# A change to a kernel

A Trainium2 kernel in raw Bass. Each change is traced through the code before it is run; then its result is given, and at the end why.

## The inputs

The reference program's inputs, by name, type and shape:

~~~text
x: float32 [8, 64, 512]
ctx_1024: float32 [8, 1601, 512]
mask_SxS2_ik0: int32 [64, 1601]
L0_xattn_Wq: float32 [512, 512]
L0_xattn_Wk: float32 [512, 512]
L0_xattn_Wv: float32 [512, 512]
L0_xattn_gru_wih: float32 [1536, 512]
L0_xattn_gru_whh: float32 [1536, 512]
L0_xattn_gru_bih: float32 [1536]
L0_xattn_gru_bhh: float32 [1536]
L0_xattn_slot_norm_w: float32 [512]
L0_xattn_input_norm_w: float32 [512]
L0_attn_ln_w: float32 [512]
L0_attn_ln_b: float32 [512]
L0_attn_A_log: float32 [512, 16]
L0_attn_B_mat: float32 [512, 16]
L0_attn_C_mat: float32 [512, 16]
L0_attn_D_vec: float32 [512]
L0_attn_out_w: float32 [512, 512]
L0_attn_out_b: float32 [512]
L0_attn_ln2_w: float32 [512]
L0_attn_ln2_b: float32 [512]
L0_attn_ffn1_w: float32 [2048, 512]
L0_attn_ffn1_b: float32 [2048]
L0_attn_ffn2_w: float32 [512, 2048]
L0_attn_ffn2_b: float32 [512]
L0_ffn_conv_w: float32 [512, 512, 3]
L0_ffn_conv_b: float32 [512]
L0_ffn_wqkv: float32 [1536, 512]
L0_ffn_bqkv: float32 [1536]
L0_ffn_wo: float32 [512, 512]
L0_ffn_bo: float32 [512]
L0_ffn_ln1_g: float32 [512]
L0_ffn_ln1_b: float32 [512]
L0_ffn_gate_w: float32 [512, 8]
L0_ffn_gate_b: float32 [8]
L0_ffn_w1: float32 [8, 512, 2048]
L0_ffn_b1: float32 [8, 2048]
L0_ffn_w2: float32 [8, 2048, 512]
L0_ffn_b2: float32 [8, 512]
L0_ffn_ln2_g: float32 [512]
L0_ffn_ln2_b: float32 [512]
L1_xattn_Wq: float32 [512, 512]
L1_xattn_bq: float32 [512]
L1_xattn_Wk: float32 [512, 512]
L1_xattn_bk: float32 [512]
L1_xattn_Wv: float32 [512, 512]
L1_xattn_bv: float32 [512]
L1_xattn_Wo: float32 [512, 512]
L1_xattn_bo: float32 [512]
L1_attn_Wq: float32 [512, 512]
L1_attn_bq: float32 [512]
L1_attn_Wk: float32 [512, 512]
L1_attn_bk: float32 [512]
L1_attn_Wv: float32 [512, 512]
L1_attn_bv: float32 [512]
L1_attn_Wo: float32 [512, 512]
L1_attn_bo: float32 [512]
L1_ffn_router_w: float32 [512, 8]
L1_ffn_w1: float32 [8, 512, 2048]
L1_ffn_w2: float32 [8, 2048, 512]
~~~

## The kernel

This version passes the check below. Parts that the changes do not touch are left out, as marked.

~~~python
import numpy as np
import concourse.bass as bass
from concourse import mybir
from contextlib import ExitStack, contextmanager
FP32, BF16, I32 = mybir.dt.float32, mybir.dt.bfloat16, mybir.dt.int32
FP32R = mybir.dt.float32r
ALU, ACT, AX = mybir.AluOpType, mybir.ActivationFunctionType, mybir.AxisListType
B, S, D = 8, 64, 512
T = B * S
P = 128
KC = D // P
M = 1601
MT = -(-M // P)
MP = MT * P
MLAST = M - (MT - 1) * P
HALF = [(0, 6), (6, MT - 6)]
H, HD = 16, 32
G = H // KC
# ... lines 19 to 22 left out
RING = 4
# ... lines 24 to 47 left out
SQ = ["ident", "ones_d", "ones", "causal0", "causal1", "earlier", "rot"]
class Marks:
    def __init__(self):
        self.at, self.per = {}, {}
class Steps:
# ... lines 53 to 60 left out
    def step(self, name=None, by=1):
        return self.load(self.own_key, name, by)
    def same(self, name, other=None):
        self.new.at[name] = self.new.at[other] if other else (self.own_key, self.count[self.own_key], self.inside)
    def done(self, name, back=0):
        key, n, loop = self.marks.at.get(name, (self.own_key, 1, None))
        per, reps = self.marks.per.get((loop, key), (0, 1))
        if loop is None:
            return self.sems[key], n
        if loop == self.inside:
            assert n - per * back >= 0, (name, n, per)
            return self.sems[key], n - per * back + self.i * per
        return self.sems[key], n + per * (reps - 1)
    def last(self, *names, back=0):
        last = {}
        for name in names:
            key, n, _ = self.marks.at.get(name, (self.own_key, 1, None))
            if n >= last.get(key, (0, None))[0]:
                last[key] = n, name
        return [self.done(name, back) for _, name in last.values()]
    def ahead(self, name, key, loop):
        self.new.at[name] = (key, self.count[key], loop)
    def own(self):
        n = self.count.get(self.own_key, 0)
        if self.inside is not None:
            n = n + self.i * self.marks.per.get((self.inside, self.own_key), (0, 1))[0]
        return self.sems[self.own_key], n
    @contextmanager
    def loop(self, eng, name, reps):
        before = dict(self.count)
# ... lines 91 to 104 left out
def build(nc, marks, new, t, stages=(1, 2, 3, 4, 5, 6)):
    ctx = ExitStack()
    with ctx:
        address = {}
        def sb(name, shape, dt=FP32):
            address[name] = nc.sbuf_base
            return ctx.enter_context(nc.sbuf_tensor(name, shape, dt))
        def part(name, of, k=0, n=D):
            return nc.alloc_sbuf_tensor_at(name, [P, KC, n], FP32R, offset=address[of] + round(4 * k * KC * D))
        X = sb("X", [P, KC, T])
        TS = [sb(f"T{k}", [P, KC, T]) for k in range(6)]
        ring = [sb(f"ring{s}", [P, KC, D]) for s in range(RING)]
        RA, RB, RC = (sb(n, [P, MT * D]) for n in ("RA", "RB", "RC"))
        n0 = HALF[0][1]
        CT = [RA[:, 0:KC * n0 * P].rearrange("p (c m) -> p c m", c=KC),
              RA[:, KC * n0 * P:KC * MP].rearrange("p (c m) -> p c m", c=KC)]
        CN = [RB[:, 0:n0 * D].rearrange("p (m d) -> p m d", d=D),
              RB[:, n0 * D:MT * D].rearrange("p (m d) -> p m d", d=D)]
        RA4 = [RA[:, k * 2048:(k + 1) * 2048].rearrange("p (c m) -> p c m", c=KC) for k in range(3)]
        RB4 = [RB[:, k * 2048:(k + 1) * 2048].rearrange("p (c m) -> p c m", c=KC) for k in range(3)]
        RC4 = [RC[:, k * 2048:(k + 1) * 2048].rearrange("p (c m) -> p c m", c=KC) for k in range(3)]
        sq = sb("sq", [P, len(SQ), P])
        causal = sq[:, SQ.index("causal0"):SQ.index("causal0") + 2, :].rearrange("p a (b k) -> p (a b) k", k=S)
        C = {n: sq[:, k, :] for k, n in enumerate(SQ)}
        vec = sb("vec", [P, NVEC])
        rows = sb("rows", [P, NROW])
        gw = sb("gw", [P, 2 * KC * E_ + HD - E_])
        kconv = sb("kconv", [P, KC, S])
        RN = sb("RN", [P, B, MT])
        bsum = sb("bsum", [P, 12])
        inws = sb("inws", [P, 4])
        rstd = sb("rstd", [P, T])
        misc = sb("misc", [P, 512])
        unread = sb("unread", [P, 1])
        idb = sb("idb", [P, P], BF16)
        PR = sb("PR", [P, 2, MP])
        PTs = sb("PTs", [P, MT, P])
        maskneg = sb("maskneg", [P, MP], BF16)
        assert address["maskneg"] == address["PTs"] + 4 * MP
        ring_part = [part(f"W_part{s}", f"ring{s}") for s in range(RING)]
        WH = [part("W_high0", "RB", 2), part("W_high1", "RC", 2), part("W_high2", "RA", 2)]
        XH, XL = part("X_high", "T4"), part("X_low", "T5")
        HH = [part("H_high0", "RB", 0), part("H_high1", "RB", 1)]
        HL = [part("H_low0", "RC", 0), part("H_low1", "RC", 1)]
        CL = [part("C_low0", "RA", 0, n0 * P), part("C_low1", "RA", n0 * P / D, HALF[1][1] * P)]
        CH = [part("C_high0", "T4", 0, n0 * P), part("C_high1", "T0", 0, HALF[1][1] * P)]
        assert address["T5"] == address["T4"] + 4 * KC * T and address["T1"] == address["T0"] + 4 * KC * T
        GH = [part("G_high0", "RA", 0), part("G_high1", "RA", 1)]
        SLH, SLL = part("state_high", "RA", 2), part("state_low", "T1")
        SNH, SNL = part("update_high", "T5"), part("update_low", "PTs")
        SQ1 = nc.alloc_sbuf_tensor_at("squares1", [P, KC, T], FP32, offset=address["PTs"])
        unused3 = nc.alloc_sbuf_tensor_at("unused", [P, 3, D], BF16, offset=address["maskneg"])
# ... lines 157 to 159 left out
        QB = PR[:, 1, 0:KC * P].rearrange("p (c k) -> p c k", c=KC)
        PS = ctx.enter_context(nc.psum_tensor("PS", [P, 8, 512], FP32))
# ... lines 162 to 168 left out
        def bank(k, n=512):
            return PS[:, k, 0:n]
# ... lines 171 to 189 left out
        slot, before, place = {}, {}, 0
        last = [None] * RING
        for name, tile in order:
            if tile is None:
                place = -(-place // RING) * RING
# ... lines 195 to 229 left out
        bank_reader = {}
        def linear_pe(pe, at, tag, terms, banks, outs, after=(), chunks=None):
            for due in at.last(*after):
                pe.wait_ge(*due)
# ... lines 234 to 283 left out
        def norm_mean(pe, at, tag, x, after, k0=0):
# ... lines 285 to 294 left out
        def norm_scale(pe, at, tag, k0=0):
# ... lines 296 to 298 left out
        def turn_over(pe, at, n, k=7):
# ... lines 300 to 304 left out
        def norm_pe(pe, at, tag, x, after, n=10):
# ... lines 306 to 314 left out
        def norm_act(act, at, tag, eps, xc):
            act.activation(unread[:, :], C["ident"][:, 0:1], ACT.Sqrt).then_inc(*at.step())
# ... lines 317 to 320 left out
        def norm_centre(dve, at, tag, x, xc, k0=0):
# ... lines 322 to 329 left out
        def norm_apply(dve, at, tag, xc, y, w=None, b=None, k0=0):
# ... lines 331 to 342 left out
        def norm_dve(dve, at, tag, x, y, w=None, b=None, xc=None, k0=0):
# ... lines 344 to 353 left out
        A_ = PTs[:, :, :]
# ... lines 355 to 361 left out
        GRU = [("whh0", "r", 0, True, False), ("whh2", "gh", 4, True, True), ("wih0", "r", 0, False, True),
# ... lines 363 to 451 left out
        def s1_pe(pe, at):
# ... lines 453 to 488 left out
            for it in range(3):
                L = f"s1.{it}"
                def scores(b, h, between=None):
                    if h == 0:
                        pe.wait_ge(*at.done(f"{L}.qb.{b}"))
                    for u in (0, 1):
                        pe.wait_ge(*at.done(f"{L}.ct{h}.{u}.{b}"))
                    for j in (0, 1):
                        if j and between:
                            between()
                        pe.wait_ge(*at.done(bank_reader[2 * h + j]))
                        m = slice(*SCOLS[h][j])
                        for c in range(KC):
                            for u in (0, 1):
                                mm = pe.matmul(PS[u * S:(u + 1) * S, 2 * h + j, 0:m.stop - m.start], QP[:, c, u * S:(u + 1) * S],
                                               CT1[u][h][:, c, m], start=(c == 0), stop=(c == KC - 1))
                        bank_reader[2 * h + j] = f"{L}.S{h}.{b}.out"
                    mm.then_inc(*at.step(f"{L}.S{h}.{b}"))
                def transposes(b, h):
                    m0, mt = HALF[h]
                    pe.wait_ge(*at.done(f"{L}.S{h}.{b}.out"))
                    if it == 0 and b == 0:
                        pe.wait_ge(*at.done("s1.pad"))
                    for k in (4, 5):
                        if bank_reader.get(k):
                            pe.wait_ge(*at.done(bank_reader[k]))
                        bank_reader[k] = f"{L}.st{h}.{b}"
                    for j in range(mt):
                        mm = pe.transpose(PS[:, 4 + j // 4, j % 4 * P:(j % 4 + 1) * P], ss[:, (m0 + j) * P:(m0 + j + 1) * P], C["ident"])
                    mm.then_inc(*at.step(f"{L}.T{h}.{b}"))
# ... lines 519 to 564 left out
                def recurrent(k, between=None):
                    w, tag, banks, first, last = GRU[k]
# ... lines 567 to 628 left out
        def s1_act(act, at):
# ... lines 630 to 632 left out
            def merged_out(j, kcs):
                g = GATES[j]
                for kc in kcs:
# ... lines 636 to 640 left out
                    act.activation(SPARE[j][kc], bank(MBANK[j][kc]).rearrange("p (c k) -> p c k", c=KC), ACT.Copy,
                                   scale=v("in_w", kc)).then_inc(*at.step(f"s1.m{g}.{kc}.out"))
# ... lines 643 to 669 left out
            for it in range(3):
# ... lines 671 to 697 left out
                def exps(b, h):
                    m0, mt = HALF[h]
                    x = A_[:, m0:m0 + mt, :]
                    act.wait_ge(*at.done(f"{L}.sub{h}.{b}"))
                    act.activation(x, x, ACT.Exp).then_inc(*at.step(f"{L}.exp{h}.{b}"))
# ... lines 703 to 707 left out
                def high(k):
# ... lines 709 to 798 left out
        def s1_dve(dve, at):
# ... lines 800 to 804 left out
            def squares(b, h):
# ... lines 806 to 809 left out
                for m in range(m0, m0 + mt):
                    dve.wait_ge(*at.own())
                    dve.scalar_tensor_tensor(out=unused[2], in0=cn(1, m), scalar=1.0, in1=cn(1, m), op0=ALU.mult, op1=ALU.mult,
                                             accum_out=ssq[:, 1, m:m + 1]).then_inc(*at.step())
# ... lines 814 to 827 left out
            for it in range(3):
# ... lines 829 to 863 left out
                def weights(b, h):
                    m0, mt = HALF[h]
                    x, sm = A_[:, m0:m0 + mt, :], stat[2 + h]
# ... lines 867 to 884 left out
                def normalise(b):
                    dve.wait_ge(*at.done(f"{L}.den1.{b}"))
                    dve.tensor_scalar(rden, PS[:, 7, 0:1], 1e-6, None, ALU.add).then_inc(*at.step(f"{L}.rd.{b}"))
                    dve.wait_ge(*at.own())
                    dve.reciprocal(rden, rden).then_inc(*at.step())
                    dve.wait_ge(*at.own())
                    if b:
                        dve.wait_ge(*at.done(f"{L}.UT.{b - 1}"))
                    dve.tensor_scalar(UN, bank(6), rden, None, ALU.mult).then_inc(*at.step(f"{L}.un.{b}"))
                def low(k):
# ... lines 895 to 975 left out
        def expert_pe(pe, at, tag, w, ahead=None, between=None, turned={}):
# ... lines 977 to 1012 left out
        def expert_high(act, at, w, k, ahead=None):
# ... lines 1014 to 1023 left out
        def expert_act(act, at, tag, w, func, bias, raw, made, ahead=None, w_ahead=None, between=None):
# ... lines 1025 to 1048 left out
        def expert_dve(dve, at, tag, w, raw, made, between=None):
# ... lines 1050 to 1214 left out
        def attn_act(act, at, tag):
            def exps(bp):
                act.wait_ge(*at.done(f"{tag}.sub{bp}"))
                act.activation(raw5[bp % 2], raw5[bp % 2], ACT.Exp, scale=HD ** -0.5).then_inc(*at.step(f"{tag}.exp{bp}"))
# ... lines 1219 to 1228 left out
        def attn_dve(dve, at, tag, O, mask, values):
            def maxima(bp):
                x, m = raw5[bp % 2], peak[bp % 2]
                ps = PS[:, 0:G, 0:KC * S].rearrange("p a (g k) -> p a g k", k=S)
                dve.wait_ge(*at.done(f"{tag}.S{bp}"))
                if bp >= 2:
                    dve.wait_ge(*at.done(f"{tag}.p{bp - 2}"))
                if mask:
                    dve.tensor_tensor(x.rearrange("p (a g) k -> p a (g k)", a=G), PS[:, 0:G, 0:KC * S],
                                      causal.rearrange("p g k -> p (g k)").unsqueeze(1).broadcast_to([P, G, KC * S]), ALU.add).then_inc(*at.step(f"{tag}.raw{bp}"))
                    dve.wait_ge(*at.own())
                    dve.tensor_reduce(m, x, AX.X, ALU.max).then_inc(*at.step())
                    dve.wait_ge(*at.own())
                    dve.tensor_tensor(x, x, m.unsqueeze(2).broadcast_to([P, H, S]), ALU.subtract).then_inc(*at.step(f"{tag}.sub{bp}"))
                    return
                dve.tensor_reduce(m.rearrange("p (a g) -> p a g", a=G), ps, AX.X, ALU.max).then_inc(*at.step())
                dve.wait_ge(*at.own())
                dve.tensor_tensor(x.rearrange("p (a g) k -> p a g k", a=G), ps,
                                  m.rearrange("p (a g) -> p a g", a=G).unsqueeze(3).broadcast_to([P, G, KC, S]), ALU.subtract).then_inc(*at.step(f"{tag}.sub{bp}"))
                at.same(f"{tag}.raw{bp}", f"{tag}.sub{bp}")
            def normalise(bp):
                x, sm = raw5[bp % 2], sums[bp % 2]
                dve.wait_ge(*at.done(f"{tag}.exp{bp}"))
                dve.tensor_reduce(sm, x, AX.X, ALU.add).then_inc(*at.step())
                dve.wait_ge(*at.own())
                dve.reciprocal(sm, sm).then_inc(*at.step())
                dve.wait_ge(*at.own())
                if bp >= 2:
                    dve.wait_ge(*at.done(f"{tag}.T{bp - 2}.3"))
                else:
                    dve.wait_ge(*at.done(f"{tag}.zero{bp}"))
                for u in (0, 1):
                    r = slice(u * S, (u + 1) * S)
                    dve.tensor_tensor(probs[bp % 2][r, :, r], x[r, :, :], sm[r, :].unsqueeze(2).broadcast_to([S, H, S]), ALU.mult).then_inc(*at.step(f"{tag}.p{bp}"))
            def out(bp):
                dve.wait_ge(*at.done(f"{tag}.O{bp}"))
                dve.tensor_copy(O[:, :, bp * P:(bp + 1) * P], PS[:, 7, :].rearrange("p (g k) -> p g k", k=P)).then_inc(*at.step(f"{tag}.O{bp}.out"))
# ... lines 1266 to 1276 left out
        def values_pe(pe, at, tag, w, x, banks, tts=range(T // P)):
# ... lines 1278 to 1289 left out
        def values_dve(dve, at, tag, V, bias, banks, tts=range(T // P)):
# ... lines 1291 to 1345 left out
        def low_part(eng, at, w, high):
            eng.wait_ge(*at.done(w + ".high"))
            eng.tensor_tensor(ring_part[slot[w]][:, :, :], wt(w)[:, :, :], high[:, :, :].bitcast(FP32), ALU.subtract).then_inc(*at.step(w + ".low"))
        def inner(xp, c):
            return xp[:, c, :, 1:S + 1]
        def linear3_pe(pe, at, tag, w, banks):
            pe.wait_ge(*at.done(w + ".low"))
            for oc in range(KC):
                if bank_reader.get(banks[oc]):
                    pe.wait_ge(*at.done(bank_reader[banks[oc]]))
                for c in range(KC):
                    if oc == 0:
                        pe.wait_ge(*at.done(f"s3.x3.low{c}"))
# ... lines 1359 to 1362 left out
        def s3_pool(pool, at):
# ... lines 1364 to 1378 left out
            pool.dma_start(PB, gates_out.unsqueeze(0).broadcast_to([P, E_, T])).then_inc(*at.load("gates_spread", "s3.pb"))
            for i in range(1, E_):
                expert_low(pool, at, MOE(i), 0)
        def s3_pe(pe, at):
# ... lines 1383 to 1398 left out
            pe.wait_ge(*at.done("s3.conv0.low"))
            for c in range(KC):
                pe.wait_ge(*at.done(f"s3.xp.low{c}"))
# ... lines 1402 to 1404 left out
            for k in (1, 2):
                pe.wait_ge(*at.done(f"s3.conv{k}.low"))
# ... lines 1407 to 1417 left out
            for due in at.last(*(f"s3.q.{c}.out" for c in range(KC)), *(f"s3.k.{c}.out" for c in range(KC))):
                pe.wait_ge(*due)
# ... lines 1420 to 1440 left out
        def s3_act(act, at):
# ... lines 1442 to 1444 left out
            for c in range(KC):
                act.wait_ge(*at.done(f"s3.ln.done.{c}"))
                act.activation(inner(XPH, c), TS[0][:, c, :].rearrange("p (b s) -> p b s", b=B), ACT.Copy).then_inc(*at.step(f"s3.xp.high{c}"))
# ... lines 1448 to 1468 left out
        def s3_dve(dve, at):
            def padded_low(c):
                dve.wait_ge(*at.done(f"s3.xp.high{c}"))
                dve.tensor_tensor(inner(XPL, c), TS[0][:, c, :].rearrange("p (b s) -> p b s", b=B), inner(XPH, c).bitcast(FP32),
                                  ALU.subtract).then_inc(*at.step(f"s3.xp.low{c}"))
            norm_centre(dve, at, "s3.ln", X, TS[0])
            norm_inverse(dve, at, "s3.ln")
            dve.wait_ge(*at.done("s3.ln.scale"))
            for c in range(KC):
                dve.tensor_tensor(by_group(TS[0][:, c, :]), by_group(TS[0][:, c, :]), spread(4), ALU.mult).then_inc(*at.step(f"s3.ln.done.{c}"))
# ... lines 1479 to 1482 left out
            for c in range(KC):
                dve.wait_ge(*at.done(f"s3.cv.{c}.out"))
                dve.tensor_tensor(X3L[:, c, :], X3[:, c, :], X3H[:, c, :].bitcast(FP32), ALU.subtract).then_inc(*at.step(f"s3.x3.low{c}"))
# ... lines 1486 to 1498 left out
            for i in range(E_):
# ... lines 1500 to 1503 left out
                for c in range(KC):
                    dve.wait_ge(*at.done(f"{L}.y{c}"))
                    to = tmp if i else acc
                    dve.wait_ge(*at.own())
                    dve.scalar_tensor_tensor(out=to[:, c, :], in0=bank(4 + c), scalar=v("b2", 4 * i + c), in1=PB[:, i, :],
                                             op0=ALU.add, op1=ALU.mult).then_inc(*at.step(f"{L}.y{c}.out"))
# ... lines 1510 to 1522 left out
        KT = RC[:, 0:KC * MP].rearrange("p (g m) -> p g m", g=KC)
        VT = RB[:, 0:MT * D].rearrange("p (m d) -> p m d", d=D)
        N4, Q4, O4 = TS[0], TS[2], TS[3]
        QS = TS[1][:, 3, 0:KC * S].rearrange("p (g q) -> p g q", g=KC)
        QSB = TS[1][:, 3, KC * S:2 * KC * S].rearrange("p (g q) -> p g q", g=KC)
# ... lines 1528 to 1542 stand in the diff
            W4 = {"wk": (ring_part[slot["s4.wo"]], ring_part[slot["s4.wk"]]), "wv": (ring_part[slot["s4.wq"]], ring_part[slot["s4.wv"]])}
        WRAP = [nc.alloc_sbuf_tensor_at("wrapped_high", [P, KC, P], FP32R, offset=-(-address["rows"] // 32) * 32 + 4 * RAT["bv3"]),
                nc.alloc_sbuf_tensor_at("wrapped_low", [P, KC, P], FP32R, offset=-(-address["rstd"] // 32) * 32)]
        M1 = (M - HALF[1][0] * P + 1) // 2 * 2
# ... lines 1547 to 1559 stand in the diff
                if b:
                    pool.wait_ge(*at.done(f"{L}.V0"))
                pool.dma_start(CT[0][:, :, :], t["ctxT"][b, :, :, 0:mt * P]).then_inc(*at.load("ctxT_loaded00", f"{N}.ct0"))
# ... lines 1563 to 1565 left out
                pool.tensor_copy(CH[0][:, :, :], CT[0][:, :, :]).then_inc(*at.step(f"{N}.high0"))
                pool.wait_ge(*at.own())
                pool.tensor_tensor(CL[0][:, :, :], CT[0][:, :, :], CH[0][:, :, :].bitcast(FP32), ALU.subtract).then_inc(*at.step(f"{N}.low0"))
                m0, mt = HALF[1]
                if b:
                    pool.wait_ge(*at.done(f"{L}.t{BLOCKS - 1}"))
                pool.dma_start(CT[1][:, :, :], t["ctxT"][b, :, :, m0 * P:(m0 + mt) * P]).then_inc(*at.load("ctxT_loaded01", f"{N}.ct1"))
        def s4_pe(pe, at):
            norm_pe(pe, at, "s4.ln", X, chunk_steps("x3.") if 3 in stages else ["x"])
            linear_pe(pe, at, "s4.q", [("s4.wq", N4)], (0, 1, 2, 3), range(KC), chunks="s4.ln.done")
            for due in at.last("s4.wk.low", "s4.wv.low", *(f"s4.q.{c}.out" for c in range(KC))):
                pe.wait_ge(*due)
            (wkh, wkl), (wvh, wvl) = W4["wk"], W4["wv"]
            def key_columns(w, wrapped, c, oc, h):
# ... lines 1580 to 1607 stand in the diff
                for j in js:
                    if j >= 2:
                        pe.wait_ge(*at.done(f"{N}.V{h}.{j - 2}.out"))
# ... lines 1611 to 1617 stand in the diff
                        pe.matmul(bank(k), CH[h][:, c, m], wvl[:, c, :], start=False, stop=False)
                        mm = pe.matmul(bank(k), CL[h][:, c, m], wvh[:, c, :], start=False, stop=(c == KC - 1))
                    mm.then_inc(*at.step(f"{N}.V{h}.{j}"))
                if js[-1] == mt - 1:
                    at.same(f"{N}.V{h}", f"{N}.V{h}.{mt - 1}")
            def scores(b, g, h):
                N = f"s4.{b}"
                if g == 0 and h == 0:
                    pe.wait_ge(*at.done(f"{N}.qs"))
                    pe.wait_ge(*at.done("s4.pad"))
                    pe.wait_ge(*at.done(f"{N}.K1.7.out"))
# ... lines 1629 to 1671 stand in the diff
                keys(b, 1)
                vals(b, 1, range(0, 1))
                scores(b, 0, 0)
                vals(b, 1, range(1, 4))
                scores(b, 0, 1)
# ... lines 1677 to 1711 stand in the diff
            if before_wk_high:
                act.wait_ge(*at.done(before_wk_high + ".used"))
            act.activation(W4["wk"][0][:, :, :], wt("s4.wk")[:, :, :], ACT.Copy).then_inc(*at.step("s4.wk.high"))
            linear_out(act, at, "s4.q", (0, 1, 2, 3), range(KC), lambda ps, c: act.activation(Q4[:, c, :], ps, ACT.Identity, bias=v("bq4", c)))
# ... lines 1716 to 1725 stand in the diff
                                       ACT.Identity, bias=v("bk4s" if h else "bk4", n // 2)).then_inc(*at.step(f"{N}.K{h}.{n}.out"))
                    if h == 0 and n >= KC:
                        act.wait_ge(*at.done(f"{N}.ct1"))
                        act.activation(CH[1][:, n - KC, :], CT[1][:, n - KC, :], ACT.Copy).then_inc(*at.step(f"{N}.high1.{n - KC}"))
            def exps(b, g, q):
                N = f"s4.{b}"
# ... lines 1732 to 1752 stand in the diff
                dve.wait_ge(*at.done("x1"))
            dve.tensor_scalar(keep, PR[:, 0, :].bitcast(I32), 0, None, ALU.not_equal).then_inc(*at.step())
# ... lines 1755 to 1760 stand in the diff
                dve.tensor_tensor(W4[w][1][:, :, :], wt(f"s4.{w}")[:, :, :], W4[w][0][:, :, :].bitcast(FP32), ALU.subtract).then_inc(*at.step(f"s4.{w}.low"))
            dve.wait_ge(*at.own())
            for to, of in zip(WRAP, W4["wk"]):
                dve.tensor_copy(to[:, :, 0:S], of[:, :, D - S:D].bitcast(FP32)).then_inc(*at.step())
                dve.tensor_copy(to[:, :, S:P], of[:, :, 0:S].bitcast(FP32)).then_inc(*at.step("s4.wrapped"))
            for c in range(KC):
# ... lines 1767 to 1787 stand in the diff
                for j in js:
                    dve.wait_ge(*at.done(f"{N}.V{h}.{j}"))
                    dve.tensor_tensor(VT[:, m0 + j, :], bank(4 + (m0 + j) % 2), row("bv4", D), ALU.add).then_inc(*at.step(f"{N}.V{h}.{j}.out"))
                    if h == 0 and j < KC:
                        dve.wait_ge(*at.done(f"{N}.high1.{j}"))
                        dve.tensor_tensor(CL[1][:, j, :], CT[1][:, j, :], CH[1][:, j, :].bitcast(FP32), ALU.subtract).then_inc(*at.step(f"{N}.low1"))
            def turn_out(b, s):
                to, of = turn_wait(dve, at, b, s)
# ... lines 1796 to 1803 stand in the diff
                q4 = Q4[:, :, b * S:(b + 1) * S]
                dve.tensor_copy(QS, q4).then_inc(*at.step())
                dve.tensor_copy(QSB[0:S, :, :], q4[S:P, :, :]).then_inc(*at.step())
                dve.tensor_copy(QSB[S:P, 0:KC - 1, :], q4[0:S, 1:KC, :]).then_inc(*at.step())
                dve.tensor_copy(QSB[S:P, KC - 1, :], q4[0:S, 0, :]).then_inc(*at.step(f"s4.{b}.qs"))
                values_in(b, 0, range(HALF[0][1]))
                values_in(b, 1, range(0, 1))
# ... lines 1811 to 1834 stand in the diff
                                             op0=ALU.add, op1=ALU.add).then_inc(*at.step(f"s4.wo_.{c}.out"))
            at.same("x4", "s4.wo_.3.out")
        N5, Q5, K5, V5, O5 = TS[0], TS[1], TS[2], TS[3], TS[4]
        trig = RC[:, 4200:4200 + 2 * T].rearrange("p (a s) -> p a s", a=2)
        def rotate_pe(pe, at, tag, x, of, cs, k0):
            for c in cs:
# ... lines 1841 to 1843 left out
                pe.matmul(bank(k0 + c), C["rot"], x[:, c, :], start=True, stop=True).then_inc(*at.step(f"{tag}.{c}"))
                bank_reader[k0 + c] = f"{tag}.{c}.out"
        def rotate_dve(dve, at, tag, x, tmp, banks):
            for c in range(KC):
                dve.wait_ge(*at.done(f"{tag}.{c}"))
                dve.tensor_tensor(tmp[:, c, :], bank(banks[c]), trig[:, 1, :], ALU.mult).then_inc(*at.step(f"{tag}.{c}.out"))
                dve.tensor_tensor(x[:, c, :], x[:, c, :], trig[:, 0, :], ALU.mult).then_inc(*at.step())
# ... lines 1851 to 2173 left out
            dve.tensor_copy(idb[:, :], C["ident"]).then_inc(*at.step("idb", AHEAD))
# ... lines 2175 to 2248 left out
~~~

## The check

Each version is built for the chip and then run in the instruction-level simulator with its race detector on. The run must end, and the outputs must be finite and agree with the reference within bounds. A version can fail by a data race, a semaphore race, a deadlock, NaN or inf, wrong values, a read of memory that it has not written, or a refusal by the build. The simulator fills memory that was never written with NaN and refuses most reads of bytes that still belong to an earlier tile. The race detector takes semaphore waits and drains, with what follows from them, as order. Queue order serves between TensorE's matmuls and transposes, except in the row-tile case below; on another engine it does not order a compute instruction's write after an earlier compute instruction's read, whatever the distance. It also counts as data races, when nothing orders them, two engines on one PSUM bank and 32-partition quadrant, reads included; two matmuls from different row tiles of one tiling mode into one bank and quadrant; and two Pool instructions in which different Q7 cores both read or both write the same 16 partitions, the cores being counted from each operand's start partition. A wait on an engine's compute instruction covers its earlier compute instructions. Most reads of SBUF or PSUM bytes last written under another tensor's name are refused, padding included.

## Change 1, to the kernel above

~~~diff
--- before.py
+++ after.py
@@ -1528,15 +1528,25 @@
         keep, flag = PTs[:, :, :].rearrange("p m k -> p (m k)"), misc[:, 0:1]
         ra_pr = RA[:, KC * n0 * P:KC * n0 * P + 2 * MP].rearrange("p (a m) -> p a m", a=2)
         prob = [PR[:, 0, :], PR[:, 1, :], ra_pr[:, 0, :], ra_pr[:, 1, :]]
+        CTX0, CTX1, SW = n0 * P, MP - n0 * P, HALF[1][1] * S
+        far = [nc.alloc_sbuf_tensor_at(f"far{k}", [P, 2, CTX1], FP32, offset=at_ - 4 * (CTX1 - CTX0))
+               for k, at_ in enumerate([address["PR"], address["PR"] + 4 * MP, address["RA"] + 4 * KC * CTX0, address["RA"] + 4 * (KC * CTX0 + MP)])]
+        farmask = nc.alloc_sbuf_tensor_at("farmask", [P, 2, CTX1], BF16, offset=address["maskneg"] - 2 * (CTX1 - CTX0))
         turned = [PTs[:, 0:4, :], PTs[:, 4:8, :],
                   TS[5][:, 2, :].rearrange("p (m q) -> p m q", q=P), TS[5][:, 3, :].rearrange("p (m q) -> p m q", q=P)]
+        turned_last = PTs[:, 8:11, :].rearrange("p m q -> p (m q)")
         least4 = [[misc[:, 4 + 4 * a + 2 * q:6 + 4 * a + 2 * q] for q in (0, 1)] for a in (0, 1)]
-        total4 = [[misc[:, 12 + 2 * a + q:13 + 2 * a + q] for q in (0, 1)] for a in (0, 1)]
-        TG = [(k, min(4, MT - k)) for k in range(0, MT, 4)]
-        NG = len(TG)
-        BLOCKS = KC * NG * 2
+        total4 = [misc[:, 12 + 2 * a:14 + 2 * a] for a in (0, 1)]
+        FOLD = kconv[:, 0, :]
+        INV = kconv[:, 2:4, :].rearrange("p a (r d) -> p a r d", d=HD)
+        PIECES = [[(m + j, q) for j in range(4)] for m in (0, 4, 8) for q in (0, 1)] + [[(12, 0), (12, 1)]]
+        PN = len(PIECES)
+        TURNED_AT = {mq: (i, k) for i, piece in enumerate(PIECES) for k, mq in enumerate(piece)}
+        VPARTS = [[0, 1, 2, 3], [4, 5, 6, 7], [8, 9, 10, 11], [12]]
+        VNEEDS = [(0, 1), (2, 3), (4, 5), (6,)]
+        BLOCKS = KC * PN
         TBANK = [4, 5, 7]
-        BY_DVE = [5, 7]
+        BY_DVE = [{3}, {3}, {3}, {1, 3, 5}]
         SCALE = HD ** -0.5
         W4 = {}
         if 4 in stages:
@@ -1547,13 +1557,17 @@
         KCOLS = [[(0, n0 * S), (n0 * S, n0 * P)], [(0, HALF[1][1] * S), (HALF[1][1] * S, M1)]]
         def head4(g, p, u):
             return 8 * (g // 2) + 4 * u + 2 * (g % 2) + p
+        def turned_at(g, i):
+            return turned_last if i == PN - 1 else turned[(6 * g + i) % 4].rearrange("p m q -> p (m q)")
         def scored(r):
-            w0, w1 = n0 * S, HALF[1][1] * S
-            return [(r * w0, w0), (n0 * P + r * w1, w1)]
+            return (CTX0 - SW, MP - SW) if r else (0, CTX0)
+        def scored_of(x, x_far, r):
+            return x_far[:, :, CTX1 - SW:CTX1] if r else x[:, 0:2 * CTX0].rearrange("p (a m) -> p a m", a=2)[:, :, 0:SW]
         def s4_pool(pool, at):
             if 3 in stages:
                 pool.wait_ge(*at.done("s3.x5"))
             pool.memset(KT[:, :, n0 * P + M1:MP], 0.0).then_inc(*at.step("s4.pad"))
+            pool.memset(kconv[:, 2:4, :], 0.0).then_inc(*at.step("s4.inv.zero"))
             for b in range(B):
                 N, L = f"s4.{b}", f"s4.{b - 1}"
                 m0, mt = HALF[0]
@@ -1580,28 +1594,28 @@
                 if h and oc == KC - 1:
                     return wrapped[:, c, :]
                 return w[:, c, oc * P + h * S:(oc + 1) * P + h * S]
-            def keys(b, h):
+            def keys(b, h, ns=range(8)):
                 N = f"s4.{b}"
-                if b == 0 and h:
-                    pe.wait_ge(*at.done("s4.wrapped"))
-                pe.wait_ge(*at.done(f"{N}.low{h}"))
-                for oc in range(KC):
-                    for j in (0, 1):
-                        n = 2 * oc + j
-                        m = slice(*KCOLS[h][j])
-                        w = m.stop - m.start
-                        if n >= 4:
-                            pe.wait_ge(*at.done(f"{N}.K{h}.{n - 4}.out"))
-                        elif h:
-                            pe.wait_ge(*at.done(f"{N}.K0.{n + 4}.out"))
-                        elif b:
-                            pe.wait_ge(*at.done(f"s4.{b - 1}.m{KC - 1}.1.{n // 2}"))
-                        for c in range(KC):
-                            high, low = key_columns(wkh, WRAP[0], c, oc, h), key_columns(wkl, WRAP[1], c, oc, h)
-                            pe.matmul(bank(n % 4, w), high, CH[h][:, c, m], start=(c == 0), stop=False)
-                            pe.matmul(bank(n % 4, w), high, CL[h][:, c, m], start=False, stop=False)
-                            mm = pe.matmul(bank(n % 4, w), low, CH[h][:, c, m], start=False, stop=(c == KC - 1))
-                        mm.then_inc(*at.step(f"{N}.K{h}.{n}"))
+                if ns[0] == 0:
+                    if b == 0 and h:
+                        pe.wait_ge(*at.done("s4.wrapped"))
+                    pe.wait_ge(*at.done(f"{N}.low{h}"))
+                for n in ns:
+                    oc = n // 2
+                    m = slice(*KCOLS[h][n % 2])
+                    w = m.stop - m.start
+                    if n >= 4:
+                        pe.wait_ge(*at.done(f"{N}.K{h}.{n - 4}.out"))
+                    elif h:
+                        pe.wait_ge(*at.done(f"{N}.K0.{n + 4}.out"))
+                    elif b:
+                        pe.wait_ge(*at.done(f"s4.{b - 1}.m{KC - 1}.1.{n // 2}"))
+                    for c in range(KC):
+                        high, low = key_columns(wkh, WRAP[0], c, oc, h), key_columns(wkl, WRAP[1], c, oc, h)
+                        pe.matmul(bank(n % 4, w), high, CH[h][:, c, m], start=(c == 0), stop=False)
+                        pe.matmul(bank(n % 4, w), high, CL[h][:, c, m], start=False, stop=False)
+                        mm = pe.matmul(bank(n % 4, w), low, CH[h][:, c, m], start=False, stop=(c == KC - 1))
+                    mm.then_inc(*at.step(f"{N}.K{h}.{n}"))
             def vals(b, h, js):
                 N = f"s4.{b}"
                 m0, mt = HALF[h]
@@ -1611,7 +1625,7 @@
                     elif h:
                         pe.wait_ge(*at.done(f"{N}.V0.{HALF[0][1] - 2 + j}.out"))
                     elif b:
-                        pe.wait_ge(*at.done(f"s4.{b - 1}.t{BLOCKS - 2 + j}.out"))
+                        pe.wait_ge(*at.done(f"s4.{b - 1}.t{BLOCKS - 1 - 2 * j}.out"))
                     for c in range(KC):
                         k, m = 4 + (m0 + j) % 2, slice(j * P, (j + 1) * P)
                         pe.matmul(bank(k), CH[h][:, c, m], wvh[:, c, :], start=(c == 0), stop=False)
@@ -1629,43 +1643,50 @@
                 for p in (0, 1):
                     if g or h:
                         pe.wait_ge(*at.done(f"{N}.m{g}.0.{p}" if h else f"{N}.m{g - 1}.1.{p}"))
-                    for late, (m, w) in enumerate(scored(h)):
+                    for late, m in enumerate(scored(h)):
                         for u in (0, 1):
                             block = 4 * (g // 2) + 2 * u + g % 2
                             place = (block - late) % 8
                             r = slice(place % 2 * S + p * HD, place % 2 * S + (p + 1) * HD)
-                            mm = pe.matmul(PS[u * S:(u + 1) * S, 2 * p + late, 0:w], (QSB if late else QS)[r, place // 2, :], KT[r, place // 2, m:m + w],
+                            mm = pe.matmul(PS[u * S:(u + 1) * S, 2 * p + late, 0:SW], (QSB if late else QS)[r, place // 2, :], KT[r, place // 2, m:m + SW],
                                            start=True, stop=True)
                     mm.then_inc(*at.step(f"{N}.S{g}.{h}.{p}"))
-            def transposes(b, g, k, q):
+            def transposes(b, g, *pieces):
                 N = f"s4.{b}"
-                m0, n = TG[k]
-                s = (g * NG + k) * 2 + q
-                if s == 2:
-                    if b:
-                        pe.wait_ge(*at.done(f"s4.{b - 1}.t{BLOCKS - 3}.out"))
-                else:
-                    free = f"{N}.t{s - 3}.out" if s >= 3 else f"{N}.V1.{HALF[1][1] - 1}.out"
-                    for due in at.last(free, *([f"{N}.p{g}.{q}"] if k == 0 else [])):
+                for i in pieces:
+                    s = g * PN + i
+                    if s >= 3:
+                        due = [f"{N}.t{s - 3}.out"]
+                    elif s < 2:
+                        due = [f"{N}.V1.{HALF[1][1] - 1 - s}.out"]
+                    else:
+                        due = [f"s4.{b - 1}.t{BLOCKS - 2}.out"] if b else []
+                    if i < 2:
+                        due.append(f"{N}.exp{g}.{i}")
+                    if i == PN - 1:
+                        due.append(f"{N}.inv{g}")
+                    for name in at.last(*due) if due else []:
+                        pe.wait_ge(*name)
+                    for j, (m, q) in enumerate(PIECES[i]):
+                        mm = pe.transpose(PS[:, TBANK[s % 3], j * P:(j + 1) * P], prob[2 * (g % 2) + q][:, m * P:(m + 1) * P], C["ident"])
+                    if i == PN - 1:
+                        mm = pe.matmul(PS[:, TBANK[s % 3], 2 * P:2 * P + S], kconv[:, 2:4, :].rearrange("p a m -> p (a m)"), FOLD, start=True, stop=True)
+                    mm.then_inc(*at.step(f"{N}.t{s}"))
+            def values(b, g, *ks):
+                N = f"s4.{b}"
+                for k in ks:
+                    if k == 0 and (g or b):
+                        pe.wait_ge(*at.done(f"{N}.o{g - 1}.out" if g else f"s4.{b - 1}.o{KC - 1}.out"))
+                    for due in at.last(*(f"{N}.t{g * PN + i}.out" for i in VNEEDS[k])):
                         pe.wait_ge(*due)
-                for j in range(n):
-                    mm = pe.transpose(PS[:, TBANK[s % 3], j * P:(j + 1) * P], prob[2 * (g % 2) + q][:, (m0 + j) * P:(m0 + j + 1) * P], C["ident"])
-                mm.then_inc(*at.step(f"{N}.t{s}"))
-            def values(b, g, k):
-                N = f"s4.{b}"
-                m0, n = TG[k]
-                s = (g * NG + k) * 2
-                if k == 0 and (g or b):
-                    pe.wait_ge(*at.done(f"{N}.o{g - 1}.out" if g else f"s4.{b - 1}.o{KC - 1}.out"))
-                for due in at.last(f"{N}.t{s}.out", f"{N}.t{s + 1}.out"):
-                    pe.wait_ge(*due)
-                for j in range(n):
-                    for a in range(G):
-                        q, r = divmod(a, 2)
-                        f = head4(g, q, r) * HD
-                        mm = pe.matmul(PS[a * HD:(a + 1) * HD, 6, 0:S], VT[:, m0 + j, f:f + HD], turned[(s + q) % 4][:, j, r * S:(r + 1) * S],
-                                       start=(m0 + j == 0), stop=(m0 + j == MT - 1))
-                mm.then_inc(*at.step(f"{N}.v{g}.{k}"))
+                    for m in VPARTS[k]:
+                        for a in range(G):
+                            q, r = divmod(a, 2)
+                            f = head4(g, q, r) * HD
+                            i, j = TURNED_AT[m, q]
+                            mm = pe.matmul(PS[a * HD:(a + 1) * HD, 6, 0:S], VT[:, m, f:f + HD], turned_at(g, i)[:, j * P + r * S:j * P + (r + 1) * S],
+                                           start=(m == VPARTS[0][0]), stop=(m == VPARTS[-1][-1]))
+                    mm.then_inc(*at.step(f"{N}.v{g}.{k}"))
             keys(0, 0)
             for b in range(B):
                 vals(b, 0, range(HALF[0][1]))
@@ -1677,35 +1698,36 @@
                 vals(b, 1, range(4, HALF[1][1]))
                 scores(b, 1, 0)
                 for g in range(KC):
-                    transposes(b, g, 0, 0)
-                    transposes(b, g, 0, 1)
-                    transposes(b, g, 1, 0)
-                    transposes(b, g, 1, 1)
-                    if g + 1 < KC:
+                    if g in (1, 2):
                         scores(b, g + 1, 1)
+                    transposes(b, g, 0, 1, 2, 3)
                     values(b, g, 0)
-                    transposes(b, g, 2, 0)
-                    transposes(b, g, 2, 1)
-                    values(b, g, 1)
-                    transposes(b, g, 3, 0)
-                    transposes(b, g, 3, 1)
-                    values(b, g, 2)
-                    if g + 2 < KC:
-                        scores(b, g + 2, 0)
-                    if g + 1 == KC and b + 1 < B:
-                        keys(b + 1, 0)
-                    values(b, g, 3)
+                    if g == 0:
+                        scores(b, 1, 1)
+                    elif g == 1:
+                        scores(b, 3, 0)
+                    elif b + 1 < B:
+                        keys(b + 1, 0, range(g - 2, g - 1))
+                    transposes(b, g, 4, 5, 6)
+                    if g == 3 and b + 1 < B:
+                        keys(b + 1, 0, range(2, 3))
+                    values(b, g, 1, 2, 3)
+                    if g == 0:
+                        scores(b, 2, 0)
+                if b + 1 < B:
+                    keys(b + 1, 0, range(3, 8))
             N = f"s4.{B - 1}"
             at.same("s4.v3.3", f"{N}.v3.3")
             at.same("s4.S3.1.1", f"{N}.S3.1.1")
             at.same("s4.wk.used", "s4.v3.3"); at.same("s4.wv.used", "s4.v3.3")
             bank_reader.update({k: f"{N}.m3.1.{k // 2}" for k in range(4)})
-            bank_reader.update({4: f"{N}.t{BLOCKS - 2}.out", 5: f"{N}.t{BLOCKS - 1}.out", 6: f"{N}.o3.out", 7: f"{N}.t{BLOCKS - 3}.out"})
+            bank_reader.update({4: f"{N}.t{BLOCKS - 1}.out", 5: f"{N}.t{BLOCKS - 3}.out", 6: f"{N}.o3.out", 7: f"{N}.t{BLOCKS - 2}.out"})
             linear_pe(pe, at, "s4.wo_", [("s4.wo", O4)], (0, 1, 2, 3), range(KC), [f"{N}.o3.out"])
         def turn_wait(eng, at, b, s):
             eng.wait_ge(*at.done(f"s4.{b}.t{s}"))
-            n = TG[s % (2 * NG) // 2][1]
-            return turned[s % 4][:, 0:n, :], PS[:, TBANK[s % 3], 0:n * P].rearrange("p (m q) -> p m q", q=P)
+            to = turned_at(s // PN, s % PN)
+            n = 2 * P + S if s % PN == PN - 1 else 4 * P
+            return to[:, 0:n], PS[:, TBANK[s % 3], 0:n]
         def s4_act(act, at):
             norm_act(act, at, "s4.ln", "eps5", TS[0])
             act.wait_ge(*at.done("s4.wk"))
@@ -1716,10 +1738,10 @@
             act.wait_ge(*at.done("s4.wv"))
             act.activation(W4["wv"][0][:, :, :], wt("s4.wv")[:, :, :], ACT.Copy).then_inc(*at.step("s4.wv.high"))
             act.wait_ge(*at.done("s4.flag"))
-            def keys_out(b, h):
+            def keys_out(b, h, ns=range(8)):
                 N = f"s4.{b}"
                 m0, mt = HALF[h]
-                for n in range(8):
+                for n in ns:
                     c0, c1 = KCOLS[h][n % 2]
                     act.wait_ge(*at.done(f"{N}.K{h}.{n}"))
                     act.activation(KT[:, n // 2, m0 * P + c0:m0 * P + c1], bank(n % 4, c1 - c0),
@@ -1732,21 +1754,38 @@
                 x = prob[2 * (g % 2) + q]
                 act.wait_ge(*at.done(f"{N}.m{g}.1.{q}"))
                 act.activation(x, x, ACT.Exp, bias=least4[g % 2][q][:, 1:2], scale=-1.0,
-                               accum_out=total4[g % 2][q]).then_inc(*at.step(f"{N}.exp{g}.{q}"))
+                               accum_out=total4[g % 2][:, q:q + 1]).then_inc(*at.step(f"{N}.exp{g}.{q}"))
             def turn_out(b, s):
                 to, of = turn_wait(act, at, b, s)
                 act.activation(to, of, ACT.Copy).then_inc(*at.step(f"s4.{b}.t{s}.out"))
+            keys_out(0, 0)
             for b in range(B):
-                for h in (0, 1):
-                    keys_out(b, h)
+                keys_out(b, 1)
                 exps(b, 0, 0)
                 exps(b, 0, 1)
                 for g in range(KC):
-                    for i in range(2 * NG):
-                        if i in (4, 6) and g + 1 < KC:
-                            exps(b, g + 1, i // 2 - 2)
-                        if i not in BY_DVE:
-                            turn_out(b, g * 2 * NG + i)
+                    for i in range(4):
+                        if i not in BY_DVE[g]:
+                            turn_out(b, g * PN + i)
+                    if g == 0:
+                        for i in (4, 5, 6):
+                            turn_out(b, g * PN + i)
+                        exps(b, g + 1, 0)
+                        exps(b, g + 1, 1)
+                    elif g < 3:
+                        exps(b, g + 1, 0)
+                        for i in (4, 5, 6):
+                            turn_out(b, g * PN + i)
+                        exps(b, g + 1, 1)
+                        if g == 2 and b + 1 < B:
+                            keys_out(b + 1, 0, range(0, 1))
+                    else:
+                        turn_out(b, g * PN + 4)
+                        if b + 1 < B:
+                            keys_out(b + 1, 0, range(1, 2))
+                        turn_out(b, g * PN + 6)
+                if b + 1 < B:
+                    keys_out(b + 1, 0, range(2, 8))
         def s4_dve(dve, at):
             dve.wait_ge(*at.done("mask"))
             if 1 in stages:
@@ -1755,6 +1794,7 @@
             dve.wait_ge(*at.own())
             dve.tensor_scalar(maskneg[:, :], keep, -NEG, NEG, ALU.mult, ALU.add).then_inc(*at.step())
             dve.tensor_reduce(flag, keep, AX.X, ALU.max).then_inc(*at.step("s4.flag"))
+            dve.tensor_tensor(FOLD, C["ident"][:, 0:S], C["ident"][:, S:P], ALU.add).then_inc(*at.step("s4.fold"))
             norm_dve(dve, at, "s4.ln", X, N4, xc=N4)
             for w in ("wk", "wv"):
                 dve.wait_ge(*at.done(f"s4.{w}.high"))
@@ -1767,21 +1807,23 @@
                 dve.wait_ge(*at.done(f"s4.q.{c}.out"))
             def maxima(b, g, h):
                 N, a = f"s4.{b}", g % 2
-                for late, (m, w) in enumerate(scored(h)):
-                    for p in (0, 1):
-                        low = least4[a][p]
-                        dve.wait_ge(*at.done(f"{N}.S{g}.{h}.{p}"))
-                        if h or late:
-                            dve.wait_ge(*at.done(f"{N}.least{g}.{h}.{p}" if late else f"{N}.m{g}.0.{p}"))
-                        dve.tensor_tensor_reduce(out=prob[2 * a + p][:, m:m + w], in0=PS[:, 2 * p + late, 0:w], in1=maskneg[:, m:m + w],
-                                                 scale=-SCALE, scalar=low[:, 1 - late:2 - late] if h or late else 3e38, op0=ALU.add, op1=ALU.min,
-                                                 accum_out=low[:, late:late + 1]).then_inc(*at.step(f"{N}.m{g}.{h}.{p}" if late else f"{N}.least{g}.{h}.{p}"))
-            def normalise(b, g, q):
-                x, sm = prob[2 * (g % 2) + q], total4[g % 2][q]
-                dve.wait_ge(*at.done(f"s4.{b}.exp{g}.{q}"))
-                dve.reciprocal(sm, sm).then_inc(*at.step())
-                dve.wait_ge(*at.own())
-                dve.tensor_scalar(x, x, sm, flag, ALU.mult, ALU.mult).then_inc(*at.step(f"s4.{b}.p{g}.{q}"))
+                for p in (0, 1):
+                    low = least4[a][p]
+                    dve.wait_ge(*at.done(f"{N}.S{g}.{h}.{p}"))
+                    if h:
+                        dve.wait_ge(*at.done(f"{N}.m{g}.0.{p}"))
+                    dve.tensor_tensor_reduce(out=scored_of(prob[2 * a + p], far[2 * a + p], h), in0=PS[:, 2 * p:2 * p + 2, 0:SW], in1=scored_of(maskneg, farmask, h),
+                                             scale=-SCALE, scalar=low[:, 0:1] if h else 3e38, op0=ALU.add, op1=ALU.min,
+                                             accum_out=low[:, h:h + 1]).then_inc(*at.step(f"{N}.m{g}.{h}.{p}"))
+            def inverse(b, g):
+                dve.wait_ge(*at.done(f"s4.{b}.exp{g}.1"))
+                if g or b:
+                    dve.wait_ge(*at.done(f"s4.{b}.t{g * PN - 1}" if g else f"s4.{b - 1}.t{BLOCKS - 1}"))
+                else:
+                    dve.wait_ge(*at.done("s4.inv.zero"))
+                for u in (0, 1):
+                    r = slice(u * S, (u + 1) * S)
+                    dve.reciprocal(INV[r, :, u, :], total4[g % 2][r, :].unsqueeze(2).broadcast_to([S, 2, HD])).then_inc(*at.step(f"s4.{b}.inv{g}"))
             def values_in(b, h, js):
                 N = f"s4.{b}"
                 m0, mt = HALF[h]
@@ -1796,8 +1838,9 @@
                 dve.tensor_copy(to, of).then_inc(*at.step(f"s4.{b}.t{s}.out"))
             def out(b, g):
                 N = f"s4.{b}"
-                dve.wait_ge(*at.done(f"{N}.v{g}.{NG - 1}"))
-                dve.tensor_copy(O4[:, g, b * S:(b + 1) * S], PS[:, 6, 0:S]).then_inc(*at.step(f"{N}.o{g}.out"))
+                dve.wait_ge(*at.done(f"{N}.v{g}.3"))
+                dve.scalar_tensor_tensor(out=O4[:, g, b * S:(b + 1) * S], in0=PS[:, 6, 0:S], scalar=flag, in1=turned_last[:, 2 * P:2 * P + S],
+                                         op0=ALU.mult, op1=ALU.mult).then_inc(*at.step(f"{N}.o{g}.out"))
             for b in range(B):
                 if b:
                     dve.wait_ge(*at.done(f"s4.{b - 1}.S3.1.1"))
@@ -1811,24 +1854,26 @@
                 maxima(b, 0, 0)
                 values_in(b, 1, range(1, 4))
                 maxima(b, 0, 1)
-                values_in(b, 1, range(4, 6))
-                normalise(b, 0, 0)
-                normalise(b, 0, 1)
-                values_in(b, 1, range(6, HALF[1][1]))
+                values_in(b, 1, range(4, HALF[1][1]))
+                maxima(b, 1, 0)
                 for g in range(KC):
-                    if g + 1 < KC:
-                        maxima(b, g + 1, 0)
-                    if g:
-                        out(b, g - 1)
-                    if g + 1 < KC:
+                    if g in (1, 2):
                         maxima(b, g + 1, 1)
-                    turn_out(b, g * 2 * NG + BY_DVE[0])
-                    if g + 1 < KC:
-                        normalise(b, g + 1, 0)
-                    turn_out(b, g * 2 * NG + BY_DVE[1])
-                    if g + 1 < KC:
-                        normalise(b, g + 1, 1)
-                out(b, KC - 1)
+                    if g == 3:
+                        turn_out(b, g * PN + 1)
+                        turn_out(b, g * PN + 3)
+                    else:
+                        turn_out(b, g * PN + 3)
+                    inverse(b, g)
+                    if g == 0:
+                        maxima(b, 1, 1)
+                    elif g == 1:
+                        maxima(b, 3, 0)
+                    elif g == 3:
+                        turn_out(b, g * PN + 5)
+                    out(b, g)
+                    if g == 0:
+                        maxima(b, 2, 0)
             for c in range(KC):
                 dve.wait_ge(*at.done(f"s4.wo_.{c}"))
                 dve.scalar_tensor_tensor(out=X[:, c, :], in0=bank(c), scalar=v("bo4", c), in1=X[:, c, :],
~~~

### Trace

1. Hunks in order.
 - Views: `far0..3` (`[P,2,896]` FP32, over PR and RA), `farmask` (BF16, over maskneg), `turned_last` in PTs, `FOLD` and `INV` in kconv. PIECES has 7 per group, so BLOCKS = 28.
 - `scored` and `scored_of` give two 448-wide spans; the Pool adds a memset of `kconv[:, 2:4, :]`.
 - `keys(b, h, ns)` becomes splittable; `vals` gets a new predecessor for banks 4 and 5.
 - `scores` uses width 448; `transposes` takes pieces, and the last piece adds a matmul against FOLD; `values` walks VPARTS.
 - PE order and the final `bank_reader` change.
 - ACT: `turn_wait`, `keys_out`, `exps` and queue order.
 - DVE: the FOLD write, `maxima` in one instruction per (h, p), `inverse` in place of `normalise`, a scaled `out`, and a new order.

2. Constants: M = 1601, MT = 13, MP = 1664, HALF = [(0,6),(6,7)]. CTX0 = 768, CTX1 = 896 and SW = 448, so `CTX1 - CTX0` = 128. `far[0]` starts 512 bytes before PR; `farmask` starts 256 bytes before maskneg. Both shifts are multiples of 32. PR and maskneg follow idb (256 bytes) and PTs (6656 bytes), so the alignment concern closes.

3. Do the two spans cover the row correctly? For h = 0, `x[:, 0:2 * CTX0]` viewed as 2 by 768 and cut to 448 gives columns 0..447 and 768..1215. For h = 1, `x_far[:, :, CTX1 - SW:CTX1]` gives far elements 448..895 and 1344..1791. Subtracting 128 gives columns 320..767 and 1216..1663. `scored(1)` = (320, 1216) names the same KT columns. Columns 320..447 are written twice with the same score, ordered by `if h: dve.wait_ge(*at.done(f"{N}.m{g}.0.{p}"))`. The geometry is right.

4. Is the new reduce legal? `in0=PS[:, 2 * p:2 * p + 2, 0:SW]` reads two banks and is the only PSUM input; 448 fp32 is 1792 bytes of each 2 KiB bank. The second input and the output lie in SBUF. By the Trainium skill's PSUM page one PSUM tensor input is allowed for VectorE. Nothing refuses it here.

5. Who writes the bytes of `farmask` before its first read, and under which name? The last printed writer is `dve.tensor_scalar(maskneg[:, :], keep, -NEG, NEG, ALU.mult, ALU.add)`. It writes under maskneg. `farmask` is a separate allocation, `nc.alloc_sbuf_tensor_at("farmask", ...)`, not a view. No line writes `farmask`. The first `maxima(0, 0, 1)` uses `in1=scored_of(maskneg, farmask, h)`, which with r = 1 returns `x_far[:, :, CTX1 - SW:CTX1]`. It reads 2 by 448 bf16 elements through the name farmask, at bytes maskneg wrote. The check refuses most reads of bytes last written under another tensor's name.

6. Could the slice avoid maskneg's bytes? `farmask` elements 448..895 map to maskneg columns 320..767, and its second row to 1216..1663, all inside the 1664 columns. The 128-column lead over PTs is never touched. So the read lies entirely on maskneg's bytes, and the mismatch stands.

7. The same question for `far`: `maxima(0, 0, 1)` writes through `far[0]`, bytes of PR. Then `exps(0, 0, 0)` does `x = prob[2 * (g % 2) + q]` and `act.activation(x, x, ACT.Exp, ...)`, where `prob[0]` is `PR[:, 0, :]`. Columns 320..767 and 1216..1663 were last written under far0 and are read as PR. That is a second refusal, after the first. `far[2]` and `far[3]` over RA repeat it for odd g.

8. Does other code cross names this way? Printed aliases such as `part("C_low0", "RA", ...)` are written as CL and read as CL; WRAP is copied into by `dve.tensor_copy(to[...], of[...])` and read by `key_columns` under its own name; the `unused` alias over maskneg supplies a throwaway output at `out=unused[2]`. So these lines give no relief for `farmask`, which no instruction fills.

9. Could something fail sooner? For b = 0 the queues before `maxima(0, 0, 1)` are: PE keys, vals, `scores(0, 0, 0)`, vals, `scores(0, 0, 1)`; ACT `keys_out(0, 0)` then `keys_out(0, 1)`; DVE `maxima(0, 0, 0)` then `values_in`. `scores(b, 0, 0)` needs `K1.7.out`, which ACT gives before any `exps`. `scores(b, 0, 1)` needs `m0.0.p`, which DVE issues before `values_in(b, 1, range(1, 4))`; the vals outputs release banks 4 and 5. No cycle stands in front of the refused read.

10. Later order, briefly. In g = 2, `keys(b + 1, 0, range(0, 1))` waits for `m3.1.0`, which DVE issues at the start of g = 2. In g = 3, key 1 precedes transposes 4 to 6 on PE, and ACT takes turn 4, key 1, turn 6; DVE takes turn 5 after `inverse`. That order drains.

11. Is `turned_last` overwritten too early? The last piece of g + 1 waits for `inv{g+1}`, which DVE issues behind `out(g)`, and a wait on an engine's compute instruction covers its earlier compute instructions. `turned` slot 2 takes piece 0 of g = 1 after piece 2 of g = 0; PE puts `values(b, 0, 1, 2, 3)` ahead of that transpose. Both close.

12. Does `INV` change under the matmul? `inverse` waits for the preceding `t{g * PN - 1}`, whose increment is on that matmul, and first for `s4.inv.zero`. Its two reciprocals fill the diagonal blocks of zeroed kconv; FOLD is ident's two halves added, so the product gives each head's reciprocal by query. `total4` is read by `inverse(g)` before `exps(g + 2)` gets its maxima. These close. Earlier users of kconv are in left-out lines.

13. Weighing: `maxima(0, 0, 1)` reads farmask on every schedule, before any output exists, from bytes last written as maskneg. The PR read behind it has the same fault. No race or cycle was found earlier. The forecast is a refused read.

Verdict before the run: it reads memory that it has not written, or goes out of bounds (chance of passing: 12 in 100).

### Result

The version read memory that it had not written, or went out of bounds.

~~~text
RuntimeError: Attempt to read data for sbuf tensor farmask_88 (id: 73) accessed memory that's potentially conflicting with
  - maskneg (line 111, 
~~~

## Trying a fix

Step 5 found it: `farmask_88` (id 73) reads bytes written as `maskneg`; the message is cut after "line 111,". Step 7's `far` has the same slip. The repair needs views under the owners' names. Separately, `maxima(b, 3, 0)` overwrites columns 1024..1215 unordered against group 1's transposes.

~~~diff
--- before.py
+++ after.py
@@ -1529,8 +1529,5 @@
         ra_pr = RA[:, KC * n0 * P:KC * n0 * P + 2 * MP].rearrange("p (a m) -> p a m", a=2)
         prob = [PR[:, 0, :], PR[:, 1, :], ra_pr[:, 0, :], ra_pr[:, 1, :]]
-        CTX0, CTX1, SW = n0 * P, MP - n0 * P, HALF[1][1] * S
-        far = [nc.alloc_sbuf_tensor_at(f"far{k}", [P, 2, CTX1], FP32, offset=at_ - 4 * (CTX1 - CTX0))
-               for k, at_ in enumerate([address["PR"], address["PR"] + 4 * MP, address["RA"] + 4 * KC * CTX0, address["RA"] + 4 * (KC * CTX0 + MP)])]
-        farmask = nc.alloc_sbuf_tensor_at("farmask", [P, 2, CTX1], BF16, offset=address["maskneg"] - 2 * (CTX1 - CTX0))
+        CTX0, SW = n0 * P, HALF[1][1] * S
         turned = [PTs[:, 0:4, :], PTs[:, 4:8, :],
                   TS[5][:, 2, :].rearrange("p (m q) -> p m q", q=P), TS[5][:, 3, :].rearrange("p (m q) -> p m q", q=P)]
@@ -1562,6 +1559,8 @@
         def scored(r):
             return (CTX0 - SW, MP - SW) if r else (0, CTX0)
-        def scored_of(x, x_far, r):
-            return x_far[:, :, CTX1 - SW:CTX1] if r else x[:, 0:2 * CTX0].rearrange("p (a m) -> p a m", a=2)[:, :, 0:SW]
+        def scored_of(x, r):
+            if r:
+                return x[:, CTX0 - SW:MP].rearrange("p (a m) -> p a m", a=3)[:, 0:3:2, :]
+            return x[:, 0:2 * CTX0].rearrange("p (a m) -> p a m", a=2)[:, :, 0:SW]
         def s4_pool(pool, at):
             if 3 in stages:
@@ -1808,4 +1807,6 @@
             def maxima(b, g, h):
                 N, a = f"s4.{b}", g % 2
+                if g >= 2 and h == 0:
+                    dve.wait_ge(*at.done(f"{N}.t{(g - 1) * PN - 1}"))
                 for p in (0, 1):
                     low = least4[a][p]
@@ -1813,5 +1814,5 @@
                     if h:
                         dve.wait_ge(*at.done(f"{N}.m{g}.0.{p}"))
-                    dve.tensor_tensor_reduce(out=scored_of(prob[2 * a + p], far[2 * a + p], h), in0=PS[:, 2 * p:2 * p + 2, 0:SW], in1=scored_of(maskneg, farmask, h),
+                    dve.tensor_tensor_reduce(out=scored_of(prob[2 * a + p], h), in0=PS[:, 2 * p:2 * p + 2, 0:SW], in1=scored_of(maskneg, h),
                                              scale=-SCALE, scalar=low[:, 0:1] if h else 3e38, op0=ALU.add, op1=ALU.min,
                                              accum_out=low[:, h:h + 1]).then_inc(*at.step(f"{N}.m{g}.{h}.{p}"))
~~~

Columns 320..1663 are 1344 = 3 times 448; rows 0 and 2 are exactly the two far spans, now under maskneg, PR and RA. The added wait on t13 closes the hidden race; t13 needs only t10.out and inv1, both issued before `maxima(b, 3, 0)`, so no cycle arises. Remaining risks are the stepped slice, which no printed line uses, and the earlier users of kconv in left-out lines. A pass is likelier than not. Chance of passing: 70 in 100.

The patched version passed the check.

The run confirms that the refusal is gone and that the `[0:3:2]` slice builds; the patched version was not run on a chip. The views address the same bytes. No run tested the wait alone; by the code, waiting on t12 would suffice (not run), so t13 also orders the write after piece 6, which reads only columns 1536..1663. "t13 needs only t10.out and inv1" is false: pieces 4 and 5 ahead of it need t8.out and t9.out, from ACT.

## Why change 1 failed

The deciding rule is the check's: most reads of bytes last written under another tensor's name are refused, this one among them. Before the change `maskneg[:, m:m + w]` read the mask under its own name.

For this refusal that is a matter of naming: the code's addresses are the right ones and hold the intended mask values, so a chip would not be harmed by it (not run).

The trace in hindsight. The forecast was right. Steps 5 and 6 decided it. Step 7's second fault, PR read after a write as `far0`, was not run alone; the patched version lacks it.

One hazard was missed by the trace and was not run alone. In g = 1, `maxima(b, 3, 0)` waits only for scores that PE issues before `transposes(b, g, 4, 5, 6)`. It writes columns 768..1215 of prob[2] and prob[3], while pieces 4 and 5 read tiles 8 to 11, columns 1024..1535. Nothing printed in the failing version orders 1024..1215; the patched version's wait on t13 does. Step 12 left earlier users of kconv to left-out lines.

To carry over. When a change adds a tensor over another's bytes, find for each read, under either name, the last write of the bytes it reads, and check that it was made under the name that reads; a view of the written tensor keeps the name, a second allocation does not.
